# Input loads shared between the SP and ACT queues in both convolution phases, with finer depthwise parts and six residual slots

A Trainium2 kernel in raw Bass, reviewed for correctness before it was run.

## The reference

~~~python
import numpy as np
import jax
import jax.numpy as jnp
def _softmax(x, axis=-1):
    return jax.nn.softmax(x, axis=axis)
def _gelu(x):
    return jax.nn.gelu(x, approximate=True)
def _silu(x):
    return jax.nn.silu(x)
def _sigmoid(x):
    return jax.nn.sigmoid(x)
def _layernorm(x, axis=-1, eps=1e-5):
    m = jnp.mean(x, axis=axis, keepdims=True)
    v = jnp.var(x, axis=axis, keepdims=True)
    return (x - m) / jnp.sqrt(v + eps)
def _scatter_add(tgt, idx, src, axis=0):
    return tgt.at[idx].add(src)
def _segment_sum(src, seg, n):
    return jax.ops.segment_sum(src, seg, n)
kernel_name = 'mk_conv_preact_d2_conv_nchw32_ba6612'
def setup_inputs(seed: int = 0):
    np.random.seed(seed)
    _w = jnp.asarray
    def _rec_inputs():
        import jax
        import jax.numpy as jnp
        _gk = jax.random.key(seed)
        x = -0.0001546 + 1 * jax.random.normal(jax.random.fold_in(_gk, 1), (8, 32, 512, 512), jnp.float32)
        return x
    x = _rec_inputs()
    def _L0_conv_setup():
        import jax, jax.numpy as jnp
        import numpy as np
        from jax import lax
        S_X = 0.05
        S_W = 0.01
        S_OUT = 0.1
        QMIN, QMAX = (-128.0, 127.0)
        N, C_IN, H, W = (16, 32, 512, 512)
        C_OUT, KH, KW = (32, 3, 3)
        def _quantize(v, scale):
            return jnp.clip(jnp.round(v / scale), QMIN, QMAX)
        key = jax.random.key(seed)
        kx, kw, kb = jax.random.split(key, 3)
        x = jax.random.normal(kx, (N, C_IN, H, W), dtype=jnp.float32)
        weight = jax.random.normal(kw, (C_OUT, C_IN, KH, KW), dtype=jnp.float32) * 0.02
        bias = jax.random.normal(kb, (C_OUT,), dtype=jnp.float32) * 0.1
        return {'x': x, 'weight': weight, 'bias': bias}
    _L0_conv_all = _L0_conv_setup()
    _L0_conv_in = {k: v for k, v in _L0_conv_all.items() if k in ('weight', 'bias', )}
    del _L0_conv_all
    def _L1_conv_setup():
        import jax, jax.numpy as jnp
        import numpy as np
        K = 5
        def _adaptive_pool_matrix(size: int, k: int) -> jnp.ndarray:
            P = np.zeros((k, size), np.float32)
            for i in range(k):
                s = i * size // k
                e = -(-(i + 1) * size // k)
                P[i, s:e] = 1.0 / (e - s)
            return jnp.asarray(P)
        key = jax.random.key(seed)
        k1, k2, k3 = jax.random.split(key, 3)
        B, Cin, Cout, H, W = (8, 32, 32, 256, 256)
        x = jax.random.normal(k1, (B, Cin, H, W), jnp.float32)
        conv_w = jax.random.normal(k2, (Cout, Cin), jnp.float32) * (1.0 / np.sqrt(Cin))
        conv_b = jax.random.normal(k3, (Cout,), jnp.float32) * 0.01
        return {'x': x, 'conv_w': conv_w, 'conv_b': conv_b}
    _L1_conv_all = _L1_conv_setup()
    _L1_conv_in = {k: v for k, v in _L1_conv_all.items() if k in ('conv_w', 'conv_b', )}
    del _L1_conv_all
    return {
        "x": x,
        "L0_conv_weight": _L0_conv_in["weight"],
        "L0_conv_bias": _L0_conv_in["bias"],
        "L1_conv_conv_w": _L1_conv_in["conv_w"],
        "L1_conv_conv_b": _L1_conv_in["conv_b"],
    }
def reference(x, L0_conv_weight, L0_conv_bias, L1_conv_conv_w, L1_conv_conv_b):
    import jax
    import jax.numpy as jnp
    def _L0_conv_ref(x, weight, bias):
        import jax, jax.numpy as jnp
        import numpy as np
        from jax import lax
        S_X = 0.05
        S_W = 0.01
        S_OUT = 0.1
        QMIN, QMAX = (-128.0, 127.0)
        N, C_IN, H, W = (16, 32, 512, 512)
        C_OUT, KH, KW = (32, 3, 3)
        def _quantize(v, scale):
            return jnp.clip(jnp.round(v / scale), QMIN, QMAX)
        x_q = _quantize(x, S_X)
        w_q = _quantize(weight, S_W)
        acc = lax.conv_general_dilated(x_q, w_q, window_strides=(1, 1), padding=((1, 1), (1, 1)), rhs_dilation=(1, 1), dimension_numbers=('NCHW', 'OIHW', 'NCHW'))
        out_fp = acc * (S_X * S_W) + bias[None, :, None, None]
        out_q = jnp.clip(jnp.round(out_fp / S_OUT), QMIN, QMAX)
        return out_q * S_OUT
    def _L1_conv_ref(x, conv_w, conv_b):
        import jax, jax.numpy as jnp
        import numpy as np
        K = 5
        def _adaptive_pool_matrix(size: int, k: int) -> jnp.ndarray:
            P = np.zeros((k, size), np.float32)
            for i in range(k):
                s = i * size // k
                e = -(-(i + 1) * size // k)
                P[i, s:e] = 1.0 / (e - s)
            return jnp.asarray(P)
        B, Cin, H, W = x.shape
        feat = jnp.einsum('bihw,oi->bohw', x, conv_w) + conv_b[None, :, None, None]
        C = feat.shape[1]
        Ph = _adaptive_pool_matrix(H, K)
        Pw = _adaptive_pool_matrix(W, K)
        filt = jnp.einsum('kh,bchw,lw->bckl', Ph, feat, Pw)
        pad = (K - 1) // 2
        if (K - 1) % 2 == 0:
            p = ((pad, pad), (pad, pad))
        else:
            p = ((pad + 1, pad), (pad + 1, pad))
        inp = feat.reshape(1, B * C, H, W)
        w = filt.reshape(B * C, 1, K, K)
        out = jax.lax.conv_general_dilated(inp, w, window_strides=(1, 1), padding=p, dimension_numbers=('NCHW', 'OIHW', 'NCHW'), feature_group_count=B * C)
        return out.reshape(B, C, H, W)
    def _gn(v, G=16, eps=1e-5):
        B_, C_, H_, W_ = v.shape
        g = v.reshape(B_, G, C_ // G, H_, W_)
        m = jnp.mean(g, axis=(2, 3, 4), keepdims=True)
        s = jnp.var(g, axis=(2, 3, 4), keepdims=True)
        return ((g - m) / jnp.sqrt(s + eps)).reshape(v.shape)
    def _ln_c(v, eps=1e-6):
        m = jnp.mean(v, axis=1, keepdims=True)
        s = jnp.var(v, axis=1, keepdims=True)
        return (v - m) / jnp.sqrt(s + eps)
    def _ln_t(v, eps=1e-5):
        m = jnp.mean(v, axis=-1, keepdims=True)
        s = jnp.var(v, axis=-1, keepdims=True)
        return (v - m) / jnp.sqrt(s + eps)
    def _to_tokens(v):
        B_, C_, H_, W_ = v.shape
        return v.reshape(B_, C_, H_ * W_).transpose(0, 2, 1)
    def _from_tokens(t, like):
        B_, C_, H_, W_ = like.shape
        return t.transpose(0, 2, 1).reshape(B_, C_, H_, W_)
    x = x + _L0_conv_ref(_gn(x), L0_conv_weight, L0_conv_bias)
    x = x + _L1_conv_ref(_gn(x), L1_conv_conv_w, L1_conv_conv_b)
    return x
_drawn_inputs = setup_inputs
def setup_inputs(seed=0):
    import zlib
    import numpy as np
    out = dict(_drawn_inputs(seed))
    spreads = {}
    factors = {}
    for name, (base, spread) in spreads.items():
        noise = np.random.default_rng([zlib.crc32(name.encode()), seed]).standard_normal(out[name].shape)
        drawn = base * np.exp(spread * noise) if base else spread * noise
        out[name] = jnp.asarray(drawn.astype(out[name].dtype))
    for name, factor in factors.items():
        out[name] = (out[name] * factor).astype(out[name].dtype)
    return out
~~~

## The kernel before

This version passed the check below.

Parts that the change does not touch are left out, as marked.

~~~python
from contextlib import ExitStack
import concourse.bass as bass
from concourse import mybir
ALU = mybir.AluOpType
ACT = mybir.ActivationFunctionType
AX = mybir.AxisListType
F32 = mybir.dt.float32
F16 = mybir.dt.float16
BF16 = mybir.dt.bfloat16
I8 = mybir.dt.int8
P = 128
C = 32
H = W = 512
Q = P // C
GROUP = 2
NBINS = 5
S_X, S_W, S_OUT = 0.05, 0.01, 0.1
EPS = 1e-5
JB = 8
B_CHUNKS = H // 4 // JB
X_SLOTS = 8
AHEAD = 6
RESIDENT = 4
XQ_SLOTS = 4
WP = W + 2
ROWS_IN, ROWS_OUT = 61, 57
BLOCKS = -(-H // ROWS_OUT)
PR = 64
MAIN, EDGE = 2 * ROWS_IN, 2 * ROWS_IN + 1
HW2 = W // 2
FP = HW2 + 2
STEPS = 8
XR_SLOTS = 4
FS = 64.0
NSHIFT = 6
TROW = 2 * NSHIFT * PR
SPLIT = 48
PAIRS_PART = 16
def edges(i):
    return i * H // NBINS, -(-(i + 1) * H // NBINS)
SHARED = [edges(i + 1)[0] for i in range(NBINS - 1)]
MAINS = [(0 if i == 0 else SHARED[i - 1] + 1, H if i == NBINS - 1 else SHARED[i]) for i in range(NBINS)]
EDGE_J = [s // 4 for s in SHARED]
J_SEGS = []
for _i in range(NBINS):
    J_SEGS.append((0 if _i == 0 else EDGE_J[_i - 1] + 1, H // 4 if _i == NBINS - 1 else EDGE_J[_i]))
    if _i < NBINS - 1:
        J_SEGS.append((EDGE_J[_i], EDGE_J[_i] + 1))
NSEG = len(J_SEGS)
def stat_groups():
    out = []
    for c in range(B_CHUNKS):
        j = c * JB
        while j < (c + 1) * JB:
            seg = next(n for n, (a, b) in enumerate(J_SEGS) if a <= j < b)
            left = min(J_SEGS[seg][1], (c + 1) * JB) - j
            n = left if left <= 4 else (left + 1) // 2
            out.append((c, j, j + n, seg))
            j += n
    return out
GROUPS = stat_groups()
NG = len(GROUPS)
SEG_GROUPS = [[g for g, t in enumerate(GROUPS) if t[3] == n] for n in range(NSEG)]
NTUP = NBINS * NG + 1
class Consts:
    pass
def weights_and_masks(nc, ctx, k, w0, b0, w1, b1):
    def tmp(name, shape, dt):
        return ctx.enter_context(nc.sbuf_tensor(name, shape, dt))
    w0f = tmp("w0f", [P, C, 9], F32)
    w0q = tmp("w0q", [P, C, 9], I8)
    loaded = ctx.enter_context(nc.semaphore("weights_loaded"))
    zeroed = ctx.enter_context(nc.semaphore("tables_zeroed"))
    quantised = ctx.enter_context(nc.semaphore("weights_quantised"))
    spread = ctx.enter_context(nc.semaphore("weights_spread"))
    pool_chain = ctx.enter_context(nc.semaphore("mask_chain"))
    chain = ctx.enter_context(nc.semaphore("weights_chain"))
    n_loads = 0
    with nc.Block() as block:
        @block.sync
        def _(sp):
            for r in range(Q):
                rows = slice(C * r, C * r + C)
                sp.dma_start(w0f[rows, :, :], w0.rearrange("o c h w -> c o (h w)")).then_inc(loaded, 16)
                sp.dma_start(k.w1t[rows, :], w1.rearrange("o c -> c o"), allow_slow_non_contiguous=True).then_inc(loaded, 16)
                sp.dma_start(k.b0col[rows, :], b0.rearrange("(o a) -> o a", a=1)).then_inc(loaded, 16)
                sp.dma_start(k.b1col[rows, :], b1.rearrange("(o a) -> o a", a=1)).then_inc(loaded, 16)
            sp.wait_ge(zeroed, 1)
            for q in range(Q):
                sp.dma_start(k.wf[q::Q, q, :], w1.rearrange("o c -> c o"), allow_slow_non_contiguous=True).then_inc(spread, 16)
        @block.gpsimd
        def _(pool):
# ... lines 93 to 146 left out
START = 1
class Counted:
    def __init__(self, nc, ctx):
        self.nc, self.ctx, self.made = nc, ctx, []
    def __call__(self, name):
        s = self.ctx.enter_context(self.nc.semaphore(name))
        self.made.append(s)
        return s
    def start(self, eng):
        for s in self.made:
            eng.sem_inc(s, START)
class GroupStatistics:
    LINKS = 9
    def __init__(self, nc, ctx, k, sem, name, width, ps):
        def tmp(n):
            return ctx.enter_context(nc.sbuf_tensor(f"{name}_{n}", [P, width], F32))
# ... lines 163 to 178 left out
    def vector_variance(self, dve, t):
        dve.wait_ge(self.product_done, t * 2 + 2 + START)
        dve.tensor_scalar(self.spread[:, :], self.ps[:, 1, 0:self.width], EPS, None, ALU.add).then_inc(self.var_ready, 1)
    def vector_rstd(self, dve, t):
        dve.wait_ge(self.root_done, t + 1 + START)
# ... lines 184 to 188 left out
    def tensor(self, pe, t):
        for i, rhs in enumerate((self.own_mean, self.spread)):
            pe.wait_ge(self.given, t * 2 + i + 1 + START)
            pe.matmul(self.ps[:, i, 0:self.width], self.k.same_group[:, :], rhs[:, :], start=True, stop=True).then_inc(self.product_done, 1)
    def scalar(self, act, t):
        act.wait_ge(self.var_ready, t + 1 + START)
        act.activation(self.root[:, :], self.spread[:, :], ACT.Sqrt).then_inc(self.root_done, 1)
def quantised_conv(nc, nb, k, x, x1, own, sums):
    with ExitStack() as ctx:
        def sb(name, shape, dt):
            return ctx.enter_context(nc.sbuf_tensor(name, shape, dt))
        sem = Counted(nc, ctx)
        N = B_CHUNKS
        xt = sb("b_x", [P, X_SLOTS, JB, W], F32)
        xs = sb("b_stream", [P, 2, JB // 2, W], F32)
        x8 = sb("b_x8", [P, JB, W], I8)
# ... lines 205 to 216 left out
        ps = ctx.enter_context(nc.psum_tensor("b_ps", [P, 3, 2, 512], F32))
        ps_g = ctx.enter_context(nc.psum_tensor("b_ps_g", [P, 2, 512], F32))
        x_loaded = [sem(f"b_x_loaded{s}") for s in range(X_SLOTS)]
        x1_stored = [ctx.enter_context(nc.semaphore(f"b_x1_stored{s}")) for s in range(X_SLOTS)]
        starter = sb("b_starter", [P, X_SLOTS], F32)
        stream_loaded = [sem(f"b_stream_loaded{s}") for s in range(2)]
        stream_read = [sem(f"b_stream_read{s}") for s in range(2)]
        first_read = sem("b_first_read")
        rounded = sem("b_rounded")
        cast = sem("b_cast")
        conv_done = sem("b_conv_done")
        out_rounded = sem("b_out_rounded")
        added = sem("b_added")
# ... lines 230 to 236 left out
        LOAD = Q * 16
        G = 4
        STREAMED = N - RESIDENT
        xv = x.rearrange("b c (n j r) w -> b n r c j w", j=JB, r=4)
        next_x = x[1:nb, :, :, :].rearrange("b c (n j r) w -> b n r c j w", j=JB, r=4)
        x1v = x1.rearrange("b (n j r) c w -> b n (r c) j w", j=JB, r=4)
        STORE = 2 * 16
        def loads_at(b, n):
            return (b + 1) * (2 * LOAD) + (0 if n < AHEAD else LOAD if n < AHEAD + X_SLOTS else 2 * LOAD)
        def load_chunk(sp, xv, b, n):
            s = n % X_SLOTS
            for r in range(Q):
                sp.dma_start(xt[C * r:C * r + C, s, :, :], xv[b, n, r, :, :, :]).then_inc(x_loaded[s], 16)
        TAKEN = [[RESIDENT + n] if n < STREAMED else [] for n in range(N)]
        for j in range(RESIDENT):
            TAKEN[N - X_SLOTS + 3 + j].append(j)
        block = ctx.enter_context(nc.Block())
        @block.sync
        def _(sp):
            sem.start(sp)
            sp.wait_ge(padded, 1 + START)
            for i, n in enumerate([*range(AHEAD, N), *range(AHEAD)]):
                if i >= X_SLOTS:
                    sp.wait_ge(first_read, i - X_SLOTS + 1 + START)
                load_chunk(sp, xv, 0, n)
            def body(b, more):
                for n in range(N + 1):
                    m = n + X_SLOTS - 3
                    if AHEAD <= m < N:
                        sp.wait_ge(x1_stored[m % X_SLOTS], (b * (2 * STORE) + (STORE if m >= X_SLOTS else 0)) + 16)
                        load_chunk(sp, xv, b, m)
                    elif more and N <= m < N + AHEAD:
                        sp.wait_ge(x1_stored[m % X_SLOTS], b * (2 * STORE) + 2 * STORE + 16)
                        load_chunk(sp, next_x, b, m - N)
                    if more and n < STREAMED:
                        for h in range(2):
                            sp.wait_ge(stream_read[h], b * STREAMED + n + START)
                            for r in range(Q):
                                sp.dma_start(xs[C * r:C * r + C, h, :, :],
                                             next_x[b, RESIDENT + n, r, :, JB // 2 * h:JB // 2 * (h + 1), :]).then_inc(stream_loaded[h], 16)
            sp.wait_ge(first_read, N - AHEAD + START)
            with sp.Fori(0, nb - 1) as b:
                body(b, True)
            body(nb - 1, False)
        @block.scalar
        def _(act):
            act.wait_ge(padded, 1 + START)
            def round_x(b, n):
                if n == 0:
                    act.wait_ge(scales, b + 1 + START)
                act.wait_ge(x_loaded[n % X_SLOTS], loads_at(b, n) + START)
                act.wait_ge(cast, b * N + n + START)
                act.activation(x8[:, :, :], xt[:, n % X_SLOTS, :, :], ACT.Identity, bias=shift[:, :],
                               scale=scale[:, :]).then_inc(rounded, 1)
            def widen_x(b, n):
                act.wait_ge(rounded, b * N + n + 1 + START)
                act.wait_ge(conv_done, b * (G * N) + max(0, G * (n - XQ_SLOTS + 1) + 1) + START)
                act.activation(xq[:, n % XQ_SLOTS, :, 1:W + 1], x8[:, :, :], ACT.Identity).then_inc(cast, 1)
            def round_out(b, n, i):
                g = G * n + i
                act.wait_ge(conv_done, b * (G * N) + g + 1 + START)
                if i % 2 == 0:
                    act.wait_ge(added, b * (2 * N) + max(0, g // 2 - 1) + START)
                act.activation(q8[:, i // 2, 2 * (i % 2):2 * (i % 2) + 2, :], ps[:, g % 3, :, :], ACT.Identity,
                               bias=k.q_bias[:, :], scale=S_X * S_W / S_OUT).then_inc(out_rounded, 1)
            def body(b, more):
                for n in range(N + 2):
                    if n < N:
                        round_x(b, n)
                    if n >= 2:
                        round_out(b, n - 2, 0)
                        round_out(b, n - 2, 1)
                    if n < N:
                        widen_x(b, n)
                    if n >= 2:
                        round_out(b, n - 2, 2)
                        round_out(b, n - 2, 3)
                if more:
                    gs.scalar(act, b + 1)
            gs.scalar(act, 0)
            with act.Fori(0, nb - 1) as b:
                body(b, True)
            body(nb - 1, False)
        @block.tensor
        def _(pe):
            def body(b, more):
                for n in range(N):
                    for i in range(G):
                        g = G * n + i
                        pe.wait_ge(out_rounded, b * (G * N) + max(0, g - 2) + START)
                        if i == 0:
                            pe.wait_ge(cast, b * N + n + 1 + START)
                        if i == G - 1 and n < N - 1:
                            pe.wait_ge(cast, b * N + n + 2 + START)
                        for j in range(2):
                            def inner(d, start, stop):
                                return pe.matmul(ps[:, g % 3, j, :], k.w0main[:, d, :, :].rearrange("p r o -> p (r o)"),
                                                 xq[:, n % XQ_SLOTS, 2 * i + j, d:d + W], start=start, stop=stop)
                            inner(0, True, False)
                            m = JB * n + 2 * i + j
                            for d in range(3):
                                if m > 0:
                                    pe.matmul(ps[0:C, g % 3, j, :], k.w0edge[P // 2:P, d, :],
                                              xq[P // 2:P, (m - 1) // JB % XQ_SLOTS, (m - 1) % JB, d:d + W], start=False, stop=False)
                                if m < N * JB - 1:
                                    pe.matmul(ps[P - C:P, g % 3, j, :], k.w0edge[0:P // 2, d, :],
                                              xq[0:P // 2, (m + 1) // JB % XQ_SLOTS, (m + 1) % JB, d:d + W], start=False, stop=False)
                            inner(1, False, False)
                            last = inner(2, False, True)
                        last.then_inc(conv_done, 1)
                if more:
                    gs.tensor(pe, b + 1)
            gs.tensor(pe, 0)
            with pe.Fori(0, nb - 1) as b:
                body(b, True)
            body(nb - 1, False)
        @block.vector
        def _(dve):
# ... lines 355 to 358 left out
            TAIL = 2 + 2 * NSEG + 1
            def take(tile, n, j0, rows):
                for j in range(rows):
                    last = dve.bn_stats(st_x[:, n * JB + j0 + j, :], tile[:, j, :])
                return last
# ... lines 364 to 367 left out
            def new_scales(t):
                gs.vector_rstd(dve, t)
                gs.link(dve, t, 9, dve.tensor_scalar(scale[:, :], gs.rstd[:, :], 1.0 / S_X, None, ALU.mult))
                dve.scalar_tensor_tensor(shift[:, :], gs.mean[:, :], -1.0, scale[:, :], ALU.mult, ALU.mult).then_inc(scales, 1)
            def body(b, more):
                tail = [0]
                def link(ins):
# ... lines 375 to 377 left out
                for n in range(N):
                    s = n % X_SLOTS
                    for m in TAKEN[n] if more else ():
                        if m < RESIDENT:
                            dve.wait_ge(x_loaded[m], loads_at(b + 1, m) + START)
                            last = take(xt[:, m, :, :], m, 0, JB)
                        else:
# ... lines 385 to 392 left out
                    for h in range(2):
                        g = 2 * n + h
                        dve.wait_ge(out_rounded, b * (G * N) + 2 * g + 2 + START)
                        rows = xt[:, s, 4 * h:4 * h + 4, :]
                        dve.scalar_tensor_tensor(rows, q8[:, h, :, :], S_OUT, rows, ALU.mult, ALU.add).then_inc(added, 1)
                    if more and n == N - 2:
                        gs.vector_spread(dve, b + 1, mv_x)
# ... lines 400 to 428 left out
            for i, n in enumerate([*range(AHEAD, N), *range(AHEAD)]):
                dve.wait_ge(x_loaded[n % X_SLOTS], LOAD * (i // X_SLOTS + 1) + START)
                last = take(xt[:, n % X_SLOTS, :, :], n, 0, JB).then_inc(first_read, 1)
            dve.wait_ge(first_read, N + START)
            means(0)
            gs.vector_spread(dve, 0, mv_x)
# ... lines 435 to 440 left out
        def _(pool):
            def body(b):
                for n in range(N):
                    s = n % X_SLOTS
                    pool.wait_ge(measured, b * N + n + 1 + START)
                    for h in range(2):
                        rows = slice(JB // 2 * h, JB // 2 * (h + 1))
                        pool.dma_start(x1v[b, n, :, rows, :], xt[:, s, rows, :]).then_inc(x1_stored[s], 16)
            for s in range(X_SLOTS):
                pool.dma_start(starter[0:1, s:s + 1], x[0, 0, 0:1, 0:1]).then_inc(x1_stored[s], 16)
            with pool.Fori(0, nb) as b:
                body(b)
            for s in range(X_SLOTS):
                pool.wait_ge(x1_stored[s], nb * 2 * STORE + 16)
def statistics_of_x1(nc, nb, k, own, mean, rstd):
    with ExitStack() as ctx:
        sem = Counted(nc, ctx)
        ps = ctx.enter_context(nc.psum_tensor("s_ps", [P, 2, 512], F32))
# ... lines 459 to 479 left out
def filters(nc, nb, k, sums, mean, rstd, rstd_cq, table_d, bias_d):
    lots = -(-nb // 4)
    with ExitStack() as ctx:
        def sb(name, shape, dt=F32):
            return ctx.enter_context(nc.sbuf_tensor(name, shape, dt))
        def sem(name):
            return ctx.enter_context(nc.semaphore(name))
# ... lines 487 to 499 left out
        ps = ctx.enter_context(nc.psum_tensor("f_ps", [P, 3, 512], F32))
# ... lines 501 to 504 left out
        def _(pe):
            pe.wait_ge(bins_ready, 1)
            pe.matmul(ps[:, 0, 0:nb * 25], k.same_channel[:, :], bins[:, :, :, :].rearrange("p b i l -> p (b i l)"),
                      start=True, stop=True).then_inc(products, 1)
            pe.wait_ge(scaled, 1)
            for b in range(nb):
# ... lines 511 to 517 left out
        def _(dve):
# ... lines 519 to 534 left out
            link(dve.tensor_tensor(bins[:, :, :, 0:NBINS - 1], bins[:, :, :, 0:NBINS - 1], rows[:, :, :, NBINS:], ALU.add))
            dve.tensor_tensor(bins[:, :, :, 1:NBINS], bins[:, :, :, 1:NBINS], rows[:, :, :, NBINS:], ALU.add).then_inc(bins_ready, 1)
            dve.wait_ge(products, 1)
            for b in range(nb):
# ... lines 539 to 603 left out
def depthwise(nc, nb, k, x1, rstd, table_d, bias_d, out):
    with ExitStack() as ctx:
        def sb(name, shape, dt):
            return ctx.enter_context(nc.sbuf_tensor(name, shape, dt))
        sem = Counted(nc, ctx)
        xt = sb("c_x", [P, 2, ROWS_IN, P], F32)
        z = sb("c_z", [P, 2, 2, PAIRS_PART, P], F16)
        feat = sb("c_feat", [P, 2, 2, C, FP], F16)
        tt = sb("c_tt", [P, C, 2, NSHIFT, PR], F16)
        xr = sb("c_xr", [P, XR_SLOTS // 2, 4, W], F32)
        rs = sb("c_rs", [P, 2], F32)
        cps = ctx.enter_context(nc.psum_tensor("c_cps", [P, 2, 8, P], F32))
        tps = ctx.enter_context(nc.psum_tensor("c_tps", [P, 2, 4, HW2], F32))
        x1_loaded = [sem(f"c_x1_loaded{i}") for i in range(2)]
        edge_loaded = sem("c_edge_loaded")
        t_loaded = [sem(f"c_t_loaded{i}") for i in range(4)]
        xr_loaded = [sem(f"c_xr_loaded{i}") for i in range(XR_SLOTS)]
        stored = [ctx.enter_context(nc.semaphore(f"c_stored{i}")) for i in range(XR_SLOTS)]
        starter = sb("c_starter", [P, XR_SLOTS], F32)
        zero_rows, started, cleared = sem("c_zero_rows"), sem("c_started"), sem("c_cleared")
        zh_done, zl_done = sem("c_zh_done"), sem("c_zl_done")
        conv_done, fh_done, fl_done = sem("c_conv_done"), sem("c_fh_done"), sem("c_fl_done")
        band_done, summed = sem("c_band_done"), sem("c_summed")
        N = BLOCKS
        TILES = N * STEPS
        assert TILES % XR_SLOTS == 0
        last_rows = H - ROWS_OUT * (N - 1)
        def valid(i):
            return (2 if i == 0 else 0), min(ROWS_IN, H + 2 - ROWS_OUT * i)
        def rows_out(i):
            return min(ROWS_OUT, H - ROWS_OUT * i)
        def xr_rows(m, lo, hi):
            base = PR * (m % XR_SLOTS % 2)
            return xr[base + lo:base + hi, m % XR_SLOTS // 2, :, :]
        x1v = x1.rearrange("b h c (q w) -> b (c q) h w", q=Q)
        assert nb % 2 == 0
        PAIRS = nb // 2
        def count(p, e, each, n):
            return p * (2 * each) + (e * each + n)
        def own(j):
            return j // N, j % N
        def another(p, e):
            return not (isinstance(p, int) and p == PAIRS - 1 and e == 1)
        def run(eng, group):
            group(0, 0, 0, True, False)
            if PAIRS > 1:
                with eng.Fori(0, PAIRS - 1) as p:
                    for e in range(2):
                        for j in range(1, N + 1):
                            group(p, e, j, True, True)
            for e in range(2):
                for j in range(1, N + 1):
                    group(PAIRS - 1, e, j, e == 0 or j < N, True)
        def x_slot(e, j):
            return (e * N + j) % 2
        def loads_of(p, e, j):
            return p * (N * 16) + ((e * N + j) // 2 + 1) * 16
        def load_x1(eng, p, e, j):
            if (e, j) not in ((0, 0), (0, 1)):
                eng.wait_ge(zl_done, count(p, e, 4 * N, 4 * (j - 1)) + START)
            de, i = own(j)
            lo, hi = valid(i)
            r0 = ROWS_OUT * i - 2
            eng.dma_start(xt[:, x_slot(e, j), lo:hi, :],
                          x1v[2 * p + e + de, :, r0 + lo:r0 + hi, :]).then_inc(x1_loaded[x_slot(e, j)], 16)
        block = ctx.enter_context(nc.Block())
        @block.sync
        def _(sp):
            def load_xr(p, e, i, s):
                m = STEPS * i + s
                sp.wait_ge(stored[m % XR_SLOTS], count(p, e, TILES // XR_SLOTS * 32, m // XR_SLOTS * 32) + 16)
                n, r0 = rows_out(i), ROWS_OUT * i
                for lo, hi in ((0, SPLIT), (SPLIT, n)):
                    sp.dma_start(xr_rows(m, lo, hi).rearrange("h c w -> h (c w)"),
                                 x1[e::2][p, r0 + lo:r0 + hi, 4 * s:4 * s + 4, :].rearrange("h c w -> h (c w)")).then_inc(xr_loaded[m % XR_SLOTS], 16)
            def load_last_edge(p, e):
                sp.dma_start(tt[EDGE:EDGE + 1, :, :, :, :].rearrange("k o t w m -> k o (t w m)"),
# ... lines 681 to 686 left out
                        dst = tt[ROWS_IN * a + lo:ROWS_IN * a + hi, 8 * g:8 * g + 8, :, :, :]
                        sp.dma_start(dst.rearrange("k o t w m -> k (o t w m)"), src).then_inc(t_loaded[g], 16)
                sp.dma_start(tt[MAIN:EDGE + 1, 8 * g:8 * g + 8, :, :, :].rearrange("k o t w m -> k o (t w m)"),
                             bias_d[0:2, e::2, :, :][:, p, 8 * g:8 * g + 8, :]).then_inc(t_loaded[g], 16)
            def group(p, e, j, pointwise, banded):
                if not banded:
                    load_x1(sp, p, e, 0)
                    load_x1(sp, p, e, 1)
                    for g in range(4):
                        load_table(p, e, g)
                for s in range(STEPS):
                    if banded:
                        load_xr(p, e, j - 1, s)
                    if pointwise and j == N and s in (5, 7):
                        sp.wait_ge(band_done, count(p, e, TILES, TILES - STEPS + s - 3) + START)
                        load_table(p, e + 1, (s - 5) // 2)
                    if pointwise and j == N and s == 7:
                        for g in (2, 3):
                            sp.wait_ge(band_done, count(p, e, TILES, TILES - STEPS + 2 * g + 2) + START)
                            load_table(p, e + 1, g)
                    if s == 5 and pointwise and (j + 2 < N or another(p, e)):
                        load_x1(sp, p, e, j + 2)
                    if banded and j == 3 and s == 2:
                        sp.wait_ge(band_done, count(p, e, TILES, STEPS) + START)
                        load_last_edge(p, e)
            sem.start(sp)
            sp.wait_ge(cleared, 1 + START)
            group(0, 0, 0, True, False)
            for p in range(PAIRS):
                for e in range(2):
                    for j in range(1, N + 1):
                        group(p, e, j, p < PAIRS - 1 or e == 0 or j < N, True)
        @block.gpsimd
        def _(pool):
            for m in range(XR_SLOTS):
                pool.dma_start(starter[0:1, m:m + 1], x1[0, 0, 0:1, 0:1]).then_inc(stored[m], 16)
            for slot in range(2):
                pool.memset(feat[96:P, slot, 0, :, :], 1.0).then_inc(started, 1)
# ... lines 725 to 727 left out
            pool.wait_ge(cleared, 1 + START)
            def group(p, e, j, pointwise, banded):
                if not banded:
                    return
                for s in range(STEPS):
                    m = STEPS * (j - 1) + s
                    n, r0 = rows_out(j - 1), ROWS_OUT * (j - 1)
                    pool.wait_ge(summed, count(p, e, TILES, m + 1) + START)
                    for lo, hi in ((0, SPLIT), (SPLIT, n)):
                        pool.dma_start(out[e::2][p, 4 * s:4 * s + 4, r0 + lo:r0 + hi, :].rearrange("c h w -> h c w"),
                                       xr_rows(m, lo, hi)).then_inc(stored[m % XR_SLOTS], 16)
            run(pool, group)
            for m in range(XR_SLOTS):
                pool.wait_ge(stored[m], nb * (TILES // XR_SLOTS) * 32 + 16)
        def positions(e, j, part):
            return xt[:, x_slot(e, j), ::-1, 32 * part:32 * part + 32].rearrange("p h (j a) -> p j a h", a=2)
        def split_part(t, part):
            return z[:, part % 2, t, :, 0:MAIN].rearrange("p j (a h) -> p j a h", a=2)
        def scale_of(e, j):
            col = (e + j // N) % 2
            return rs[:, col:col + 1]
        def convert_next(p, e, j, s):
            if s % 2:
                return None
            if s < STEPS - 2:
                return j, s // 2 + 1
            return (j + 1, 0) if j + 1 < N or another(p, e) else None
        @block.scalar
        def _(act):
            def high(p, e, j, part):
                act.wait_ge(x1_loaded[x_slot(e, j)], loads_of(p, e, j) + START)
                if j in (0, N - 1, N) and part == 0:
                    act.wait_ge(zero_rows, count(p, e, 2, 2 if j == N - 1 else 3 if j == N else 1) + START)
                if (e, j) != (0, 0) or part > 1:
                    act.wait_ge(conv_done, count(p, e, TILES, STEPS * j + 2 * (part - 1)) + START)
                act.activation(split_part(0, part), positions(e, j, part), ACT.Identity, scale=scale_of(e, j)).then_inc(zh_done, 1)
            def group(p, e, j, pointwise, banded):
                if not pointwise:
                    return
                if not banded:
                    high(p, e, 0, 0)
                else:
                    act.wait_ge(band_done, count(p, e, TILES, STEPS * (j - 1)) + START)
                for s in range(STEPS):
                    nxt = convert_next(p, e, j, s)
                    if nxt is not None:
                        high(p, e, *nxt)
                    act.wait_ge(conv_done, count(p, e, TILES, STEPS * j + s + 1) + START)
                    dst = feat[0:MAIN, (e * N + j) % 2, 0, :, 1:FP - 1].rearrange("p o (q j) -> p o q j", q=Q)[:, :, :, 8 * s:8 * s + 8]
                    act.activation(dst, cps[0:MAIN, s % 2, :, :].rearrange("p j (q o) -> p o q j", q=Q), ACT.Identity).then_inc(fh_done, 1)
            act.wait_ge(cleared, 1 + START)
            run(act, group)
        @block.vector
        def _(dve):
            def low(p, e, j, part):
                dve.wait_ge(zh_done, count(p, e, 4 * N, 4 * j + part + 1) + START)
                dve.scalar_tensor_tensor(split_part(1, part), positions(e, j, part), scale_of(e, j), split_part(0, part),
                                         ALU.mult, ALU.subtract).then_inc(zl_done, 1)
            def group(p, e, j, pointwise, banded):
                if not banded:
                    dve.tensor_copy(rs[:, 0:1], rstd[:, 0:1])
                    dve.memset(xt[:, 0, 0:2, :], 0.0).then_inc(zero_rows, 1)
                    low(p, e, 0, 0)
                for s in range(STEPS):
                    if pointwise and s == 3 and j == N - 2:
                        dve.wait_ge(zl_done, count(p, e, 4 * N, 4 * (N - 2)) + START)
                        dve.memset(xt[:, x_slot(e, N - 1), valid(N - 1)[1]:, :], 0.0).then_inc(zero_rows, 1)
                    if pointwise and s == 3 and j == N - 1 and another(p, e):
                        dve.wait_ge(zl_done, count(p, e, 4 * N, 4 * (N - 1)) + START)
                        dve.memset(xt[:, x_slot(e, N), 0:2, :], 0.0)
                        dve.tensor_copy(scale_of(e, N), rstd[:, e + 1::2][:, bass.ds(p, 1)]).then_inc(zero_rows, 1)
                    if pointwise:
                        dve.wait_ge(fh_done, count(p, e, TILES, STEPS * j + s + 1) + START)
                        hi, lo = (feat[0:MAIN, (e * N + j) % 2, t, :, 1:FP - 1].rearrange("p o (q j) -> p o q j", q=Q)[:, :, :, 8 * s:8 * s + 8]
                                  for t in range(2))
                        dve.tensor_tensor(lo, cps[0:MAIN, s % 2, :, :].rearrange("p j (q o) -> p o q j", q=Q), hi,
                                          ALU.subtract).then_inc(fl_done, 1)
                        nxt = convert_next(p, e, j, s)
                        if nxt is not None:
                            low(p, e, *nxt)
                    if banded:
                        m = STEPS * (j - 1) + s
                        n = rows_out(j - 1)
                        dve.wait_ge(band_done, count(p, e, TILES, m + 1) + START)
                        dve.wait_ge(xr_loaded[m % XR_SLOTS], count(p, e, TILES // XR_SLOTS * 32, (m // XR_SLOTS + 1) * 32) + START)
                        for h in range(2):
                            res = xr_rows(m, 0, n).rearrange("h c (j p) -> h p c j", p=2)[:, 1 - h, :, :]
# ... lines 815 to 821 left out
            dve.wait_ge(cleared, 1 + START)
            run(dve, group)
        @block.tensor
        def _(pe):
            wh = k.wh[:, :, :].rearrange("p q o -> p (q o)")
            wl = k.wl[:, :, :].rearrange("p q o -> p (q o)")
            def pointwise(p, e, j, s):
                if s % 2 == 0:
                    pe.wait_ge(zl_done, count(p, e, 4 * N, 4 * j + s // 2 + 1) + START)
                pe.wait_ge(fl_done, count(p, e, TILES, max(0, STEPS * j + s - 1)) + START)
                for c in range(8):
                    zh, zl = (z[:, s // 2 % 2, t, 8 * (s % 2) + c, :] for t in range(2))
                    dst = cps[:, s % 2, c, :]
                    pe.matmul(dst, zh, wh, start=True, stop=False)
                    pe.matmul(dst, zh, wl, start=False, stop=False)
                    last = pe.matmul(dst, zl, wh, start=False, stop=True)
                last.then_inc(conv_done, 1)
            def banded(p, e, i, s):
                rows = EDGE + 1 if i in (0, N - 1) else MAIN + 1
                if s == 0:
                    pe.wait_ge(fl_done, count(p, e, TILES, STEPS * (i + 1)) + START)
                if i == 0 and s % 2 == 0:
                    pe.wait_ge(t_loaded[s // 2], count(p, e, 80, 80) + START)
                if i == N - 1 and s == 0:
                    pe.wait_ge(edge_loaded, count(p, e, 16, 16) + START)
                pe.wait_ge(summed, count(p, e, TILES, max(0, STEPS * i + s - 1)) + START)
                for o in range(4 * s, 4 * s + 4):
                    n = 0
                    for d in range(3):
                        for tp, fp in ((0, 0), (0, 1), (1, 0)):
                            last = pe.matmul(tps[:, s % 2, o % 4, :], tt[0:rows, o, tp, 2 * d:2 * d + 2, :].rearrange("k w m -> k (w m)"), feat[0:rows, (e * N + i) % 2, fp, o, d:d + HW2],
                                             start=(n == 0), stop=(n == 8))
                            n += 1
                last.then_inc(band_done, 1)
            def group(p, e, j, do_pointwise, do_banded):
                for s in range(STEPS):
                    if do_pointwise:
                        pointwise(p, e, j, s)
                    if do_banded:
                        banded(p, e, j - 1, s)
            run(pe, group)
def conv_preact_2(nc, x, w0, b0, w1, b1, out):
    nb = x.shape[0]
    x1 = nc.dram_tensor("x1_scratch", [nb, H, C, W], F32).ap()
    table_d = nc.dram_tensor("table_scratch", [nb + 1, 2, C * TROW], F16).ap()
    bias_d = nc.dram_tensor("bias_scratch", [3, nb, C, 2 * 3 * 2 * PR], F16).ap()
    with ExitStack() as ctx:
        def sb(name, shape, dt):
            return ctx.enter_context(nc.sbuf_tensor(name, shape, dt))
# ... lines 871 to 874 left out
        with ExitStack() as first:
            def early(name, shape, dt):
                return first.enter_context(nc.sbuf_tensor(name, shape, dt))
# ... lines 878 to 894 left out
            with nc.sbuf_tensor("sums", [P, nb, NSEG, 2 * NBINS - 1], F32) as sums:
# ... lines 896 to 899 left out
_INS = ["x", "L0_conv_weight", "L0_conv_bias", "L1_conv_conv_w", "L1_conv_conv_b"]
_OUTS = [((8, 32, 512, 512), "float32")]
def kernel(**inputs):
# ... lines 903 to 908 left out
    for name in _INS:
        a = _np.ascontiguousarray(inputs[name])
        arrays[f"in_{name}_dram"] = a
        args.append(nc.dram_tensor(f"in_{name}_dram", a.shape, _mybir.dt.from_np(a.dtype), kind="ExternalInput").ap())
    for i, (shape, dtype) in enumerate(_OUTS):
        dt = _mybir.dt.from_np(_np.dtype(dtype))
        args.append(nc.dram_tensor(f"out_{i}_dram", shape, dt, kind="ExternalOutput").ap())
# ... lines 916 to 920 left out
~~~

## The change

The change moves part of the load-issue work off the SP queue. In the quantised convolution SP issues the first two row groups of each chunk and ACT the other two; in the depthwise phase ACT issues the x1 block loads while SP's body becomes a hardware loop. The fp16 split of x1 is cut into eight parts of 8 pairs instead of four of 16, so that conversion, pointwise matmul and evacuation advance together step by step. The SBUF freed from `z` pays for two more residual tiles in `xr`, so SP can prefetch further ahead.

~~~diff
--- before.py
+++ after.py
@@ -29,14 +29,14 @@
 MAIN, EDGE = 2 * ROWS_IN, 2 * ROWS_IN + 1
 HW2 = W // 2
 FP = HW2 + 2
 STEPS = 8
-XR_SLOTS = 4
+XR_SLOTS = 6
 FS = 64.0
 NSHIFT = 6
 TROW = 2 * NSHIFT * PR
 SPLIT = 48
-PAIRS_PART = 16
+PAIRS_PART = 8
 def edges(i):
     return i * H // NBINS, -(-(i + 1) * H // NBINS)
 SHARED = [edges(i + 1)[0] for i in range(NBINS - 1)]
 MAINS = [(0 if i == 0 else SHARED[i - 1] + 1, H if i == NBINS - 1 else SHARED[i]) for i in range(NBINS)]
@@ -242,33 +242,36 @@
         x1v = x1.rearrange("b (n j r) c w -> b n (r c) j w", j=JB, r=4)
         STORE = 2 * 16
         def loads_at(b, n):
             return (b + 1) * (2 * LOAD) + (0 if n < AHEAD else LOAD if n < AHEAD + X_SLOTS else 2 * LOAD)
-        def load_chunk(sp, xv, b, n):
+        def load_chunk(eng, xv, b, n, rows):
             s = n % X_SLOTS
-            for r in range(Q):
-                sp.dma_start(xt[C * r:C * r + C, s, :, :], xv[b, n, r, :, :, :]).then_inc(x_loaded[s], 16)
+            for r in rows:
+                eng.dma_start(xt[C * r:C * r + C, s, :, :], xv[b, n, r, :, :, :]).then_inc(x_loaded[s], 16)
+        def load_first(eng, rows):
+            for i, n in enumerate([*range(AHEAD, N), *range(AHEAD)]):
+                if i >= X_SLOTS:
+                    eng.wait_ge(first_read, i - X_SLOTS + 1 + START)
+                load_chunk(eng, xv, 0, n, rows)
+        def load_ahead(eng, b, m, more, rows):
+            if AHEAD <= m < N:
+                eng.wait_ge(x1_stored[m % X_SLOTS], (b * (2 * STORE) + (STORE if m >= X_SLOTS else 0)) + 16)
+                load_chunk(eng, xv, b, m, rows)
+            elif more and N <= m < N + AHEAD:
+                eng.wait_ge(x1_stored[m % X_SLOTS], b * (2 * STORE) + 2 * STORE + 16)
+                load_chunk(eng, next_x, b, m - N, rows)
         TAKEN = [[RESIDENT + n] if n < STREAMED else [] for n in range(N)]
         for j in range(RESIDENT):
             TAKEN[N - X_SLOTS + 3 + j].append(j)
         block = ctx.enter_context(nc.Block())
         @block.sync
         def _(sp):
             sem.start(sp)
             sp.wait_ge(padded, 1 + START)
-            for i, n in enumerate([*range(AHEAD, N), *range(AHEAD)]):
-                if i >= X_SLOTS:
-                    sp.wait_ge(first_read, i - X_SLOTS + 1 + START)
-                load_chunk(sp, xv, 0, n)
+            load_first(sp, (0, 1))
             def body(b, more):
                 for n in range(N + 1):
-                    m = n + X_SLOTS - 3
-                    if AHEAD <= m < N:
-                        sp.wait_ge(x1_stored[m % X_SLOTS], (b * (2 * STORE) + (STORE if m >= X_SLOTS else 0)) + 16)
-                        load_chunk(sp, xv, b, m)
-                    elif more and N <= m < N + AHEAD:
-                        sp.wait_ge(x1_stored[m % X_SLOTS], b * (2 * STORE) + 2 * STORE + 16)
-                        load_chunk(sp, next_x, b, m - N)
+                    load_ahead(sp, b, n + X_SLOTS - 3, more, (0, 1))
                     if more and n < STREAMED:
                         for h in range(2):
                             sp.wait_ge(stream_read[h], b * STREAMED + n + START)
                             for r in range(Q):
@@ -300,8 +303,9 @@
                 act.activation(q8[:, i // 2, 2 * (i % 2):2 * (i % 2) + 2, :], ps[:, g % 3, :, :], ACT.Identity,
                                bias=k.q_bias[:, :], scale=S_X * S_W / S_OUT).then_inc(out_rounded, 1)
             def body(b, more):
                 for n in range(N + 2):
+                    load_ahead(act, b, n + X_SLOTS - 5, more, (2, 3))
                     if n < N:
                         round_x(b, n)
                     if n >= 2:
                         round_out(b, n - 2, 0)
@@ -310,10 +314,13 @@
                         widen_x(b, n)
                     if n >= 2:
                         round_out(b, n - 2, 2)
                         round_out(b, n - 2, 3)
+                load_ahead(act, b, N + AHEAD - 1, more, (2, 3))
                 if more:
                     gs.scalar(act, b + 1)
+            load_first(act, (2, 3))
+            act.wait_ge(first_read, N - AHEAD + START)
             gs.scalar(act, 0)
             with act.Fori(0, nb - 1) as b:
                 body(b, True)
             body(nb - 1, False)
@@ -659,9 +666,9 @@
         def loads_of(p, e, j):
             return p * (N * 16) + ((e * N + j) // 2 + 1) * 16
         def load_x1(eng, p, e, j):
             if (e, j) not in ((0, 0), (0, 1)):
-                eng.wait_ge(zl_done, count(p, e, 4 * N, 4 * (j - 1)) + START)
+                eng.wait_ge(zl_done, count(p, e, STEPS * N, STEPS * (j - 1)) + START)
             de, i = own(j)
             lo, hi = valid(i)
             r0 = ROWS_OUT * i - 2
             eng.dma_start(xt[:, x_slot(e, j), lo:hi, :],
@@ -689,10 +696,8 @@
                 sp.dma_start(tt[MAIN:EDGE + 1, 8 * g:8 * g + 8, :, :, :].rearrange("k o t w m -> k o (t w m)"),
                              bias_d[0:2, e::2, :, :][:, p, 8 * g:8 * g + 8, :]).then_inc(t_loaded[g], 16)
             def group(p, e, j, pointwise, banded):
                 if not banded:
-                    load_x1(sp, p, e, 0)
-                    load_x1(sp, p, e, 1)
                     for g in range(4):
                         load_table(p, e, g)
                 for s in range(STEPS):
                     if banded:
@@ -703,20 +708,14 @@
                     if pointwise and j == N and s == 7:
                         for g in (2, 3):
                             sp.wait_ge(band_done, count(p, e, TILES, TILES - STEPS + 2 * g + 2) + START)
                             load_table(p, e + 1, g)
-                    if s == 5 and pointwise and (j + 2 < N or another(p, e)):
-                        load_x1(sp, p, e, j + 2)
                     if banded and j == 3 and s == 2:
                         sp.wait_ge(band_done, count(p, e, TILES, STEPS) + START)
                         load_last_edge(p, e)
             sem.start(sp)
             sp.wait_ge(cleared, 1 + START)
-            group(0, 0, 0, True, False)
-            for p in range(PAIRS):
-                for e in range(2):
-                    for j in range(1, N + 1):
-                        group(p, e, j, p < PAIRS - 1 or e == 0 or j < N, True)
+            run(sp, group)
         @block.gpsimd
         def _(pool):
             for m in range(XR_SLOTS):
                 pool.dma_start(starter[0:1, m:m + 1], x1[0, 0, 0:1, 0:1]).then_inc(stored[m], 16)
@@ -739,33 +738,33 @@
             run(pool, group)
             for m in range(XR_SLOTS):
                 pool.wait_ge(stored[m], nb * (TILES // XR_SLOTS) * 32 + 16)
         def positions(e, j, part):
-            return xt[:, x_slot(e, j), ::-1, 32 * part:32 * part + 32].rearrange("p h (j a) -> p j a h", a=2)
+            return xt[:, x_slot(e, j), ::-1, 16 * part:16 * part + 16].rearrange("p h (j a) -> p j a h", a=2)
         def split_part(t, part):
             return z[:, part % 2, t, :, 0:MAIN].rearrange("p j (a h) -> p j a h", a=2)
         def scale_of(e, j):
             col = (e + j // N) % 2
             return rs[:, col:col + 1]
         def convert_next(p, e, j, s):
-            if s % 2:
-                return None
-            if s < STEPS - 2:
-                return j, s // 2 + 1
+            if s < STEPS - 1:
+                return j, s + 1
             return (j + 1, 0) if j + 1 < N or another(p, e) else None
         @block.scalar
         def _(act):
             def high(p, e, j, part):
                 act.wait_ge(x1_loaded[x_slot(e, j)], loads_of(p, e, j) + START)
                 if j in (0, N - 1, N) and part == 0:
                     act.wait_ge(zero_rows, count(p, e, 2, 2 if j == N - 1 else 3 if j == N else 1) + START)
                 if (e, j) != (0, 0) or part > 1:
-                    act.wait_ge(conv_done, count(p, e, TILES, STEPS * j + 2 * (part - 1)) + START)
+                    act.wait_ge(conv_done, count(p, e, TILES, STEPS * j + part - 1) + START)
                 act.activation(split_part(0, part), positions(e, j, part), ACT.Identity, scale=scale_of(e, j)).then_inc(zh_done, 1)
             def group(p, e, j, pointwise, banded):
                 if not pointwise:
                     return
                 if not banded:
+                    load_x1(act, p, e, 0)
+                    load_x1(act, p, e, 1)
                     high(p, e, 0, 0)
                 else:
                     act.wait_ge(band_done, count(p, e, TILES, STEPS * (j - 1)) + START)
                 for s in range(STEPS):
@@ -774,14 +773,20 @@
                         high(p, e, *nxt)
                     act.wait_ge(conv_done, count(p, e, TILES, STEPS * j + s + 1) + START)
                     dst = feat[0:MAIN, (e * N + j) % 2, 0, :, 1:FP - 1].rearrange("p o (q j) -> p o q j", q=Q)[:, :, :, 8 * s:8 * s + 8]
                     act.activation(dst, cps[0:MAIN, s % 2, :, :].rearrange("p j (q o) -> p o q j", q=Q), ACT.Identity).then_inc(fh_done, 1)
+                if j + 2 < N or another(p, e):
+                    load_x1(act, p, e, j + 2)
             act.wait_ge(cleared, 1 + START)
-            run(act, group)
+            group(0, 0, 0, True, False)
+            for p in range(PAIRS):
+                for e in range(2):
+                    for j in range(1, N + 1):
+                        group(p, e, j, p < PAIRS - 1 or e == 0 or j < N, True)
         @block.vector
         def _(dve):
             def low(p, e, j, part):
-                dve.wait_ge(zh_done, count(p, e, 4 * N, 4 * j + part + 1) + START)
+                dve.wait_ge(zh_done, count(p, e, STEPS * N, STEPS * j + part + 1) + START)
                 dve.scalar_tensor_tensor(split_part(1, part), positions(e, j, part), scale_of(e, j), split_part(0, part),
                                          ALU.mult, ALU.subtract).then_inc(zl_done, 1)
             def group(p, e, j, pointwise, banded):
                 if not banded:
@@ -789,23 +794,23 @@
                     dve.memset(xt[:, 0, 0:2, :], 0.0).then_inc(zero_rows, 1)
                     low(p, e, 0, 0)
                 for s in range(STEPS):
                     if pointwise and s == 3 and j == N - 2:
-                        dve.wait_ge(zl_done, count(p, e, 4 * N, 4 * (N - 2)) + START)
+                        dve.wait_ge(zl_done, count(p, e, STEPS * N, STEPS * (N - 2)) + START)
                         dve.memset(xt[:, x_slot(e, N - 1), valid(N - 1)[1]:, :], 0.0).then_inc(zero_rows, 1)
                     if pointwise and s == 3 and j == N - 1 and another(p, e):
-                        dve.wait_ge(zl_done, count(p, e, 4 * N, 4 * (N - 1)) + START)
+                        dve.wait_ge(zl_done, count(p, e, STEPS * N, STEPS * (N - 1)) + START)
                         dve.memset(xt[:, x_slot(e, N), 0:2, :], 0.0)
                         dve.tensor_copy(scale_of(e, N), rstd[:, e + 1::2][:, bass.ds(p, 1)]).then_inc(zero_rows, 1)
                     if pointwise:
+                        nxt = convert_next(p, e, j, s)
+                        if nxt is not None:
+                            low(p, e, *nxt)
                         dve.wait_ge(fh_done, count(p, e, TILES, STEPS * j + s + 1) + START)
                         hi, lo = (feat[0:MAIN, (e * N + j) % 2, t, :, 1:FP - 1].rearrange("p o (q j) -> p o q j", q=Q)[:, :, :, 8 * s:8 * s + 8]
                                   for t in range(2))
                         dve.tensor_tensor(lo, cps[0:MAIN, s % 2, :, :].rearrange("p j (q o) -> p o q j", q=Q), hi,
                                           ALU.subtract).then_inc(fl_done, 1)
-                        nxt = convert_next(p, e, j, s)
-                        if nxt is not None:
-                            low(p, e, *nxt)
                     if banded:
                         m = STEPS * (j - 1) + s
                         n = rows_out(j - 1)
                         dve.wait_ge(band_done, count(p, e, TILES, m + 1) + START)
@@ -825,13 +830,12 @@
         def _(pe):
             wh = k.wh[:, :, :].rearrange("p q o -> p (q o)")
             wl = k.wl[:, :, :].rearrange("p q o -> p (q o)")
             def pointwise(p, e, j, s):
-                if s % 2 == 0:
-                    pe.wait_ge(zl_done, count(p, e, 4 * N, 4 * j + s // 2 + 1) + START)
+                pe.wait_ge(zl_done, count(p, e, STEPS * N, STEPS * j + s + 1) + START)
                 pe.wait_ge(fl_done, count(p, e, TILES, max(0, STEPS * j + s - 1)) + START)
                 for c in range(8):
-                    zh, zl = (z[:, s // 2 % 2, t, 8 * (s % 2) + c, :] for t in range(2))
+                    zh, zl = (z[:, s % 2, t, c, :] for t in range(2))
                     dst = cps[:, s % 2, c, :]
                     pe.matmul(dst, zh, wh, start=True, stop=False)
                     pe.matmul(dst, zh, wl, start=False, stop=False)
                     last = pe.matmul(dst, zl, wh, start=False, stop=True)
~~~

## The check

The check is the build for the chip, then a run in the instruction-level simulator with its race detector on. The run must end, and the outputs must be finite and agree with the reference within bounds. The ways it can end:

A. it passes
B. a data race: two accesses to the same memory (SBUF, PSUM or DRAM) that nothing orders, a PSUM bank conflict among them
C. a semaphore race: a wait that different increments can meet, or an increment or clear that is not ordered with a wait and can change what the wait sees
D. deadlock or hang: instructions wait on each other for ever, whether the build finds the cycle, the simulator stops, or the run times out
E. NaN or inf turns up in an output or on the way
F. wrong values: finite, but they differ from the reference by more than the check allows
G. a read of memory that was never written or still holds another tile's data, or an access out of bounds
H. the build refuses the kernel: no space, an operand or instruction that the hardware rules do not allow, or a check of the builder such as low-precision accumulation
I. the chip stops the program with an error

## The review, before the run

**Space and shapes.** `z` shrinks from 16384 to 8192 bytes per partition and `xr` grows from 16384 to 24576. `starter` gains 8 bytes, so the total is almost unchanged. TILES = 72 divides by 6. Slot `m % 6` keeps the parity of m, so the partition halves still match.

**Residual slots.** Each slot holds 12 tiles per image, with two loads and two stores each. `stored` waits of `m // XR_SLOTS * 32` plus 16 and `xr_loaded` waits of `(m // XR_SLOTS + 1) * 32` agree. SP's table waits (band_done 66, 68, 70, 72) come after the residual tiles those bands need. Safe.

**Chunk loads.**
- SP covers m = 5..21. ACT covers m = 3..20, then `N + AHEAD - 1` = 21. Each chunk 6..21 gets four DMAs, 64 counts.
- Reuse is gated on both queues by `x1_stored`, or by `first_read` in the first pass. Neither queue can start the next load of a slot while the other's half is missing.
- At trip n ACT waits for the store of chunk n-5, whose outputs it rounded at trip n-3.
- Vector needs next-image chunk j at its trip 11+j. ACT issues it at the start of its trip 13+j, before `round_out(11+j)`. No cycle.
- Every `x_loaded` wait still includes SP DMAs, which SP issues after `sem.start(sp)`.

**Depthwise parts.**
- There are 72 high and 72 low parts per image, matching `STEPS * N`.
- `high` reuses `z[part % 2]` after `STEPS * j + part - 1` convolutions, so the PE has read part-2.
- `low` now runs before the `fh_done` wait. Its part s+1 needs only pointwise step s-1, so there is no deadlock.
- `cps` halves occupy separate banks and stay ordered by `fh_done` and `fl_done`.

**x1 blocks.** ACT loads 0 and 1, then j+2 at the end of group j, after `zl_done` reaches 8(j+1). High of block j+2 comes one group later. The zeroed rows are disjoint from the loaded rows.

**SP hardware loop.** The visible sources index `[e::2][p]`, as pool's looped stores do. The table source is not shown with a register p; small build risk.

**Least trusted: the START increments in `depthwise`.** `sem.start(sp)` adds 1 to each semaphore in creation order: `x1_loaded`, ..., `zero_rows`, `started`, `cleared`, `zh_done`, `zl_done`, and so on.

Previously SP issued `load_x1` after all of these. The `x1_loaded` wait in `high` therefore ordered every START before ACT's first `zh_done` increment.

Now ACT issues that DMA itself, after only `act.wait_ge(cleared, 1 + START)`. That orders the STARTs up to `cleared`, but not those of `zh_done` and `zl_done`.

ACT may also finish two highs with no answer from vector, because `if (e, j) != (0, 0) or part > 1` skips the `conv_done` wait for parts 0 and 1. Vector's first wait on `zh_done` is for `>= 2`. It can be met by START + high0, or by high0 + high1 with START still to come.

The PE's first wait, `zl_done >= 2`, has the same weakness. Moving `low` ahead of `fh_done` lets low0 + low1 reach 2 without the START of `zl_done`. In the old order low1 came after `fh_done`, hence after that PE wait.

Later waits recover: the PE's `fl_done >= 1` at step 0 can be met only by its START. `zero_rows` and `x1_loaded` are created before `cleared` and stay ordered.

In practice SP's increments land long before the first DMA completes, and either set includes the needed part. The values should therefore be right. A detector that reasons about order rather than time can still report the wait.

Numerics and initialisation are otherwise unchanged.

Chances: A 39, B 4, C 43, D 4, E 1, F 2, G 1, H 5, I 1.

Forecast: C

## The result

The version failed with a semaphore race.

~~~text
SemaphoreRace: DVE (I-14499) waits for semaphore $177 c_zh_done >= 2, which can be met by SP (I-6671) (incremented it to 1), Activation (I-11386) (incremented it to 2) and also by Activation (I-11386) (incremented it to 2), Activation (I-11388) (incremented it to 3): on hardware the wait may pass after either.
~~~

## The repair

A later version passed the same check. Against the failing version:

~~~diff
--- before.py
+++ after.py
@@ -621,22 +621,23 @@
         rs = sb("c_rs", [P, 2], F32)
         cps = ctx.enter_context(nc.psum_tensor("c_cps", [P, 2, 8, P], F32))
         tps = ctx.enter_context(nc.psum_tensor("c_tps", [P, 2, 4, HW2], F32))
         x1_loaded = [sem(f"c_x1_loaded{i}") for i in range(2)]
         edge_loaded = sem("c_edge_loaded")
         t_loaded = [sem(f"c_t_loaded{i}") for i in range(4)]
         xr_loaded = [sem(f"c_xr_loaded{i}") for i in range(XR_SLOTS)]
         stored = [ctx.enter_context(nc.semaphore(f"c_stored{i}")) for i in range(XR_SLOTS)]
         starter = sb("c_starter", [P, XR_SLOTS], F32)
-        zero_rows, started, cleared = sem("c_zero_rows"), sem("c_started"), sem("c_cleared")
+        zero_rows, started = sem("c_zero_rows"), sem("c_started")
         zh_done, zl_done = sem("c_zh_done"), sem("c_zl_done")
         conv_done, fh_done, fl_done = sem("c_conv_done"), sem("c_fh_done"), sem("c_fl_done")
         band_done, summed = sem("c_band_done"), sem("c_summed")
+        cleared = sem("c_cleared")
         N = BLOCKS
         TILES = N * STEPS
         assert TILES % XR_SLOTS == 0
         last_rows = H - ROWS_OUT * (N - 1)
         def valid(i):
             return (2 if i == 0 else 0), min(ROWS_IN, H + 2 - ROWS_OUT * i)
         def rows_out(i):
             return min(ROWS_OUT, H - ROWS_OUT * i)
         def xr_rows(m, lo, hi):
~~~

## Which parts matter

Each of these was run through the same check:

- only the part of the repair at lines 634 to 634 (from `N = BLOCKS`) of the failing version: was refused by the build ("AssertionError: semaphore name "c_cleared" already allocated /   line 921, in kernel: conv_preact_2(nc, *args) /   line 904, in conv_preact_2: depthwise(nc, nb, k, x1, rstd_cq, table_d, bias_d, out)")

## Why

**Fault.** `depthwise` uses counted semaphores. `sem.start(sp)` runs `eng.sem_inc(s, START)` over `self.made` in creation order, and the waits on them add `START`. Where the work increments alone could meet a wait, it is unambiguous only if the START is ordered before the wait or before the work increments it could be confused with.

In the failing version the relevant creation order is `zero_rows, started, cleared`, then `zh_done, zl_done`, then the rest. ACT opens with `act.wait_ge(cleared, 1 + START)`. The value 2 needs the START of `cleared` plus the one increment that signals clearing. So the wait proves that SP has issued the STARTs up to `cleared`. It proves nothing about `zh_done`, which comes later in the list.

Before the change a second ordering covered this. SP issued `load_x1` after `sem.start(sp)`, and `high` waits on `x1_loaded`. A finished load therefore implied that every START had been issued. The change moves `load_x1(act, p, e, 0)` and `load_x1(act, p, e, 1)` to ACT. The `x1_loaded` wait now needs only that semaphore's own START, an early one, and ACT's own DMA.

**Arithmetic of the message.**
- Vector's first `low(p, e, 0, 0)` waits for `count(0, 0, 72, 1) + START` = 2 on `zh_done`.
- ACT's first group runs `high` for part 0. At s = 0 it runs `high` for part 1, since `convert_next` returns `(0, 1)`.
- Part 0 waits for vector's `zero_rows` memset, which vector issues before this wait. Neither part waits for `low` or the PE, because `if (e, j) != (0, 0) or part > 1` skips the `conv_done` wait.
- The value 2 is reached by START + part 0, or by part 0 + part 1 with START still to come. These are the two sets printed: SP to 1 with Activation I-11386 to 2, and I-11386 with I-11388 to 3.

The skip of `conv_done` for parts 0 and 1 was already in the passing version. The finer parts did not create this ambiguity, because the old wait was also 2.

**Repair.** It is one move in two lines: `cleared` leaves the earlier tuple and `cleared = sem("c_cleared")` becomes the last `sem(...)` created. Its START is then the last that SP issues. Meeting `cleared >= 2` now implies every other START. ACT, vector, pool and SP wait for it before their main work. The PE's first wait is on `zl_done`, which vector increments only after that wait. The alternative set for `zh_done` can no longer occur.

This is a real ordering; it does not merely hide the report. The work order of the convolution is unchanged.

Adding the new line alone was refused by the build, "semaphore name "c_cleared" already allocated", so it needs the removal from the tuple with it. The removal alone was not run. No line of the repair is unrelated.

**Not settled.** The PE's first `zl_done >= 2` had the same weakness, since vector can now run parts 0 and 1 of `low` before it waits for `fh_done`. The tool stopped at `zh_done`, so whether it would have reported that one next is not shown. The move orders both. Keeping the first two x1 loads on SP would also restore the old ordering (not run).

## On a chip

Only the checker objects, as far as the code shows. Both sets contain part 0 of `high`, which is the data that vector reads after this wait, and a START that arrives late can only make a wait stricter, never let it pass too soon. This rests on the code, and no run on a chip is shown.

## The review in hindsight

The review was right, with C at 43 against A at 39. The step that decided it was to ask what ACT's remaining wait still proved: "That orders the STARTs up to `cleared`, but not those of `zh_done` and `zl_done`." It came from reading the creation order against `act.wait_ge(cleared, 1 + START)`, and from noticing that the DMA which used to carry SP's order had moved to ACT.

It then named the same two sets that the tool printed: "It can be met by START + high0, or by high0 + high1 with START still to come." It also found the skipped `conv_done` wait that lets ACT make two increments unanswered.

It kept the harm to the data apart from the checker's complaint: "The values should therefore be right." That agrees with the code. No real flaw shows. The narrow margin over A reflected doubt about whether the detector reasons by order or by time, and the run settled that.

## What to carry to other kernels

When a DMA or another producer moves from one engine to another, list what its completion used to prove about the old engine's earlier instructions, beyond the data itself. If semaphores are raised to a base value by one engine, make the gate that the engines wait on the last one raised, and check that its wait cannot be met without its own base increment; passing it then implies that the others were raised. For each first wait on such a semaphore, check whether the producer alone can reach the value without the base increment.
